# A change to a kernel

A Trainium2 kernel in raw Bass. Each change is traced through the code before it is run; then its result is given, and at the end why.

## The inputs

From the reference program:

~~~python
kernel_name = 'mk_adj_resnorm_d1_adj_r2_8bceb8'
_drawn_inputs = setup_inputs
def setup_inputs(seed: int=0):
    np.random.seed(seed)
    _w = jnp.asarray
    def _rec_inputs():
        import jax
        import jax.numpy as jnp
        _gk = jax.random.key(seed)
        x = -0.0004039 + 1 * jax.random.normal(jax.random.fold_in(_gk, 1), (32, 256, 384), jnp.float32)
        _a = jax.random.bernoulli(jax.random.fold_in(_gk, 2), 0.0625, (32, 256, 256))
        _af = _a.astype(jnp.float32)
        adj = _af
        return (x, adj)
    x, adj = _rec_inputs()
    def _L0_gnn_setup():
        import jax, jax.numpy as jnp
        import numpy as np
        B, S, H, L = (32, 256, 384, 2)
        def _layer_norm(z, a, b, eps=0.001):
            mu = jnp.mean(z, axis=-1, keepdims=True)
            sigma = jnp.std(z, axis=-1, keepdims=True, ddof=1)
            return (z - mu) / (sigma + eps) * a + b
        key = jax.random.key(seed)
        ks = jax.random.split(key, 6)
        hidden_state = jax.random.normal(ks[0], (B, S, H), dtype=jnp.float32)
        adjacency_matrix = (jax.random.uniform(ks[1], (B, S, S)) < 0.2).astype(jnp.float32)
        W_left = 0.05 * jax.random.normal(ks[2], (L, H, H), dtype=jnp.float32)
        W_right = 0.05 * jax.random.normal(ks[3], (L, H, H), dtype=jnp.float32)
        W_lin = 0.05 * jax.random.normal(ks[4], (L, H, H), dtype=jnp.float32)
        b_lin = jnp.zeros((L, H), dtype=jnp.float32)
        ln_a = jnp.ones((L, H), dtype=jnp.float32)
        ln_b = jnp.zeros((L, H), dtype=jnp.float32)
        return {'hidden_state': hidden_state, 'adjacency_matrix': adjacency_matrix, 'W_left': W_left, 'W_right': W_right, 'W_lin': W_lin, 'b_lin': b_lin, 'ln_a': ln_a, 'ln_b': ln_b}
    _L0_gnn_all = _L0_gnn_setup()
    _L0_gnn_in = {k: v for k, v in _L0_gnn_all.items() if k in ('W_left', 'W_right', 'W_lin', 'b_lin', 'ln_a', 'ln_b')}
    del _L0_gnn_all
    return {'x': x, 'adj': adj, 'L0_gnn_W_left': _L0_gnn_in['W_left'], 'L0_gnn_W_right': _L0_gnn_in['W_right'], 'L0_gnn_W_lin': _L0_gnn_in['W_lin'], 'L0_gnn_b_lin': _L0_gnn_in['b_lin'], 'L0_gnn_ln_a': _L0_gnn_in['ln_a'], 'L0_gnn_ln_b': _L0_gnn_in['ln_b']}
def setup_inputs(seed=0):
    import zlib
    import numpy as np
    out = dict(_drawn_inputs(seed))
    spreads = {'L0_gnn_b_lin': (0.0, 0.1), 'L0_gnn_ln_a': (1.0, 0.2), 'L0_gnn_ln_b': (0.0, 0.1)}
    factors = {}
    for name, (base, spread) in spreads.items():
        noise = np.random.default_rng([zlib.crc32(name.encode()), seed]).standard_normal(out[name].shape)
        drawn = base * np.exp(spread * noise) if base else spread * noise
        out[name] = jnp.asarray(drawn.astype(out[name].dtype))
    for name, factor in factors.items():
        out[name] = (out[name] * factor).astype(out[name].dtype)
    return out
~~~

## The kernel

This version passes the check below. Parts that the changes do not touch are left out, as marked.

~~~python
from contextlib import ExitStack
import concourse.bass as bass
from concourse import mybir
F32 = mybir.dt.float32
F32R = mybir.dt.float32r
ALU = mybir.AluOpType
ACT = mybir.ActivationFunctionType
P = 128
PAIR = 2
PHASES = 4
LN_EPS = 1e-3
SUM_EPS = 1e-10
OUT_EPS = 1e-5
PASSES = (("hi", "hi"), ("lo", "hi"), ("hi", "lo"))
class Slot:
    def __init__(self, pair, phase):
        self.pair, self.phase = pair, phase
        self.parity = phase % PAIR
        self.layer = phase // PAIR
        self.batch = pair * PAIR + self.parity
    @staticmethod
    def count(n):
        if isinstance(n, int):
            return max(n, 0)
        assert n.min_val > 0
        return n
    def shift(self, d):
        return Slot(self.pair + (self.phase + d) // PHASES, (self.phase + d) % PHASES)
    def done(self, per_slot, k):
        n = self.pair * (PHASES * per_slot) + (self.phase * per_slot + k)
        return self.count(n)
    def done_batch(self, per_batch, k):
        n = self.pair * (PAIR * per_batch) + (self.parity * per_batch + k)
        return self.count(n)
    def done_own(self, per, k):
        n = self.pair * per + k
        return self.count(n)
def build(nc, x, adj, w_left, w_right, w_lin, b_lin, ln_a, ln_b, out):
    B, S, H = x.shape
    L = w_left.shape[0]
    NS, NH = S // P, H // P
    assert S == 2 * P and H == 3 * P and L == 2 and B % PAIR == 0
    PAIRS = B // PAIR
# ... lines 44 to 49 stand in the diff
            return ctx.enter_context(nc.sbuf_tensor(name, shape, dt))
        def bank(name, shape):
            return ctx.enter_context(nc.psum_tensor(name, shape, F32))
        def sem(name):
            return ctx.enter_context(nc.semaphore(name))
        def parts(name, shape):
            return {"hi": sb(name + "_hi", shape, F32R), "lo": sb(name + "_lo", shape, F32R)}
        wr = parts("wr", [P, L, NH, H])
        wl = parts("wl", [P, L, NH, H])
        wt = parts("wt", [P, L, NH, H])
        w_stage = sb("w_stage", [P, 3, NH, H])
        b_row = sb("b_row", [P, L, H])
        a_row = sb("a_row", [P, H])
        c_row = sb("c_row", [P, H])
        a_col = sb("a_col", [P, NH])
        c_col = sb("c_col", [P, NH])
        ident = sb("ident", [P, P])
        later = sb("later", [P, NS, P])
# ... lines 68 to 76 stand in the diff
        hl = parts("hl", [P, PAIR, NS, HL])
        y = sb("y", [P, PAIR, NS, H])
        h_full = sb("h_full", [P, NH, S])
        g = parts("g", [P, NH, 2 * S])
        hl_full = sb("hl_full", [P, NS, H])
        masked = sb("masked", [P, NS, SCORES])
        expd = sb("expd", [P, NS, S])
        p_full = sb("p_full", [P, NS, S])
        pt = parts("pt", [P, NS, S])
        z = sb("z", [P, NS, H])
        stats = sb("stats", [P, NS, 6])
        moments = sb("moments", [P, NS, 2])
        sum_eps = sb("sum_eps", [P, NS])
        std = sb("std", [P, NS])
        denom = sb("denom", [P, NS])
        inv_std = sb("inv_std", [P, NS])
        shift = sb("shift", [P, NS])
        out_stats = sb("out_stats", [P, NS, 6])
        out_moments = sb("out_moments", [P, NS, 2])
        out_var = sb("out_var", [P, PAIR, NS])
        out_inv = sb("out_inv", [P, PAIR, NS])
        out_mean = sb("out_mean", [P, PAIR, NS])
        out_shift = sb("out_shift", [P, PAIR, NS])
        proj = [bank(f"proj{c}", [P, 2 * S]) for c in range(NH)]
        score = [bank(f"score{j}", [P, 2 * S]) for j in range(NS)]
        ctx_ps = bank("ctx_ps", [P, NS, 2 * S])
        tr = bank("tr", [P, 2 * S])
        tr_bank = [tr[:, 0:S], ctx_ps[:, 0, 0:S], ctx_ps[:, 1, 0:S]]
        lin_bank = [[score[1][:, 0:H], ctx_ps[:, 0, 0:H], ctx_ps[:, 1, 0:H]], [proj[c][:, 0:H] for c in range(NH)]]
        w_loaded = [[sem(f"w{l}{n}_loaded") for n in ("right", "left", "lin")] for l in range(L)]
# ... lines 107 to 115 stand in the diff
        ones_ready = sem("ones_ready")
        wt_done = sem("wt_done")
        wt_hi_ready = sem("wt_hi_ready")
# ... lines 119 to 126 stand in the diff
        g_hi_ready = sem("g_hi_ready")
        g_lo_ready = sem("g_lo_ready")
# ... lines 129 to 133 left out
        masked_ready = sem("masked_ready")
        summed_ready = sem("summed_ready")
        exp_ready = sem("exp_ready")
        p_full_ready = sem("p_full_ready")
# ... lines 138 to 142 left out
        moments_ready = sem("moments_ready")
        std_ready = sem("std_ready")
# ... lines 145 to 155 stand in the diff
        out_stats_ready = sem("out_stats_ready")
        out_moments_ready = sem("out_moments_ready")
# ... lines 158 to 160 left out
        out_ready = sem("out_ready")
        def element(dram, b):
# ... lines 163 to 168 stand in the diff
                    eng.to_reg(value)
        block = ctx.enter_context(nc.Block())
        def run_slots(eng, slot, first, last):
            first()
            for phase in (0, 1):
                slot(Slot(0, phase), at_start=(phase == 0), at_end=False)
            with eng.Fori(0, PAIRS - 1) as pair:
                for phase in (2, 3):
                    slot(Slot(pair, phase), at_start=False, at_end=False)
                for phase in (0, 1):
                    slot(Slot(pair + 1, phase), at_start=False, at_end=False)
            for phase in (2, 3):
                slot(Slot(PAIRS - 1, phase), at_start=False, at_end=(phase == 3))
            last()
# ... lines 183 to 201 stand in the diff
                             allow_slow_non_contiguous=True).then_inc(rows_loaded, 16)
                sp.dma_start(c_col[:, :], ln_b[0].rearrange("(k p) -> p k", p=P),
                             allow_slow_non_contiguous=True).then_inc(rows_loaded, 16)
                sp.dma_start(a_row[:, :], ln_a[1].partition_broadcast(P)).then_inc(rows_loaded, 16)
                sp.dma_start(c_row[:, :], ln_b[1].partition_broadcast(P)).then_inc(rows_loaded, 16)
                for n, w in enumerate((w_right, w_left)):
                    sp.wait_ge(w_lo_ready, (n + 1) * NH)
                    load_w(1, n, w)
                sp.wait_ge(wt_done, NH)
                load_w(1, 2, w_lin)
            def store(s):
# ... lines 213 to 243 stand in the diff
            sp.wait_ge(stored[0], 16 * PAIRS)
            sp.wait_ge(stored[1], 16 * (PAIRS - 1))
            sp.wait_ge(stored_half, 2 * 16)
        @block.tensor
        def _(pe):
            def transpose_lin(l, blocks):
# ... lines 250 to 256 stand in the diff
                        pe.wait_ge(g_lo_ready, k + 1)
                    for o in range(NH):
# ... lines 259 to 278 stand in the diff
                    pe.wait_ge(hl_full_ready, s.done(NS, c + 1 - NS))
                if s.phase == 1 and isinstance(s.pair, int):
                    pe.wait_ge(wt_lo_ready, NH + c + 1)
                for w, at in ((wr, 0), (wl, S)):
                    for k in range(NH):
                        for n, (a, b) in enumerate(PASSES):
                            if c == 0 and at == 0 and n == 0:
                                pe.wait_ge(ht_hi_ready, s.done(NH, k + 1))
                            if c == 0 and n < 2:
                                part_ready = w_hi_ready if a == "hi" else w_lo_ready
                                pe.wait_ge(part_ready, (2 * s.layer + at // S) * NH + k + 1)
                            if c == 0 and at == 0 and n == 2:
                                pe.wait_ge(ht_lo_ready, s.done(NH, k + 1))
                            last = nc.tensor.matmul(proj[c][:, at:at + S],
                                                    w[a][:, s.layer, k, c * P:(c + 1) * P],
                                                    ht[b][:, s.parity, k, :],
                                                    start=(k == 0 and n == 0), stop=(k == NH - 1 and n == 2))
                last.then_inc(g_done, 1)
            def linear(s, i):
                pe.wait_ge(g_lo_ready, s.done(NH, i + 1))
                for k in range(NH):
                    if i == 0:
                        pe.wait_ge(wt_lo_ready, NH * s.layer + k + 1)
                    for n, (a, b) in enumerate(PASSES):
                        last = nc.tensor.matmul(proj[i][:, 0:H], ht[a][:, s.parity, k, i * P:(i + 1) * P],
                                                wt[b][:, s.layer, k, :],
                                                start=(k == 0 and n == 0), stop=(k == NH - 1 and n == 2))
                last.then_inc(hl_done, 1)
# ... lines 307 to 313 stand in the diff
                        last = nc.tensor.matmul(score[j][:, 0:SCORES], ht[a][:, s.parity, k, j * P:(j + 1) * P],
                                                g[b][:, k, j * P:j * P + SCORES],
                                                start=(k == 0 and n == 0), stop=(k == NH - 1 and n == 2))
# ... lines 317 to 324 stand in the diff
                        q = i if j == 0 else 1 - i
                        for n, (a, b) in enumerate(PASSES):
                            wide = HL if b == "hi" else H
                            last = nc.tensor.matmul(ctx_ps[:, i, 0:wide], pt[a][:, j, q * P:(q + 1) * P],
                                                    hl[b][:, s.parity, j, 0:wide],
# ... lines 330 to 362 stand in the diff
                scores(s, 0)
                if at_start:
                    transpose_lin(1, (1, 2))
                scores(s, 1)
# ... lines 367 to 373 stand in the diff
        @block.scalar
        def _(act):
            def take_w(l, n):
                w = (wr, wl)[n]
                act.wait_ge(w_loaded[l][n], 16)
                for k in range(NH):
                    nc.scalar.copy(w["hi"][:, l, k], w_stage[:, n, k]).then_inc(w_hi_ready, 1)
            def take_lin(l, blocks):
                for k in blocks:
                    act.wait_ge(wt_done, NH * l + k + 1)
                    nc.scalar.copy(wt["hi"][:, l, k, :], lin_bank[l][k]).then_inc(wt_hi_ready, 1)
# ... lines 385 to 394 stand in the diff
                act.wait_ge(g_done, s.done(NH, c + 1))
                act.wait_ge(score_done, s.done(NS, 0))
                nc.scalar.copy(g["hi"][:, c, :], proj[c][:, :]).then_inc(g_hi_ready, 1)
            def take_hl(s, i):
                act.wait_ge(hl_full_ready, s.done(NS, i + 1))
                act.wait_ge(ctx_done, s.done(NS, -NS))
                nc.scalar.copy(hl["hi"][:, s.parity, i, 0:H], hl_full[:, i, :]).then_inc(hl_hi_ready, 1)
            def exponent(s, j):
                act.wait_ge(summed_ready, s.done(NS, j + 1))
                act.wait_ge(p_full_ready, s.done(NS, j + 1 - NS))
# ... lines 405 to 415 stand in the diff
                    act.wait_ge(scaled_ready, s.done_batch(NS, i + 1))
                    nc.scalar.activation(yi, yi, ACT.Relu).then_inc(rectified_ready, 1)
            def finish_block(s, i):
                nc.scalar.activation(y[:, s.parity, i, :], y[:, s.parity, i, :], ACT.Identity,
                                     bias=out_shift[:, s.parity, i:i + 1],
                                     scale=out_inv[:, s.parity, i:i + 1]).then_inc(out_ready, 1)
            def finish(s):
# ... lines 423 to 445 stand in the diff
                    take_w(1, 0)
                take_hl(s, 0)
                if not at_end:
                    take_h(nxt)
                if before.layer == 1 and not (isinstance(s.pair, int) and s.pair == 0):
                    finish(before)
# ... lines 452 to 459 stand in the diff
                if at_start:
                    take_lin(1, (1, 2))
# ... lines 462 to 472 stand in the diff
                act.wait_ge(out_ready, LAST.done_batch(NS, 1))
                act.dma_start(out[LAST.batch, 0:P], y[:, LAST.parity, 0]).then_inc(stored_half, 16)
            run_slots(act, slot, first, last)
        @block.vector
        def _(dve):
            def split_lin(l, blocks):
                for k in blocks:
# ... lines 480 to 485 stand in the diff
                    if s.layer == 1:
# ... lines 487 to 493 stand in the diff
                nc.vector.tensor_tensor(g["lo"][:, c, :], proj[c][:, :], g["hi"][:, c, :].bitcast(F32),
                                        ALU.subtract).then_inc(g_lo_ready, 1)
            def add_bias(s, i):
                dve.wait_ge(hl_done, s.done(NS, i + 1))
                dve.wait_ge(hl_lo_ready, s.done(NS, i + 1 - NS))
                nc.vector.tensor_tensor(hl_full[:, i, :], proj[i][:, 0:H], b_row[:, s.layer, :],
                                        ALU.add).then_inc(hl_full_ready, 1)
            def mask_scores(s, j):
                dve.wait_ge(score_done, s.done(NS, j + 1))
                dve.wait_ge(mask_ready, s.done_batch(1, 1))
                dve.wait_ge(exp_ready, s.done(NS, j + 1 - NS))
                nc.vector.tensor_tensor(masked[:, j, :], score[j][:, 0:SCORES], mask[:, s.parity, j, :],
                                        ALU.mult).then_inc(masked_ready, 1)
                dve.wait_ge(masked_ready, s.done(NS, j + 1))
                nc.vector.tensor_tensor(masked[:, j, 0:P], masked[:, j, 0:P], masked[:, j, 2 * P:3 * P],
                                        ALU.add).then_inc(summed_ready, 1)
            def weigh(s, j):
                dve.wait_ge(exp_ready, s.done(NS, j + 1))
                nc.vector.tensor_tensor(p_full[:, j, :], expd[:, j, :], adj_t[:, s.parity, j, :],
                                        ALU.mult).then_inc(p_full_ready, 1)
            def take_p(s, j):
                dve.wait_ge(p_full_ready, s.done(NS, j + 1))
                dve.wait_ge(ctx_done, s.done(NS, 0))
                nc.vector.tensor_copy(pt["hi"][:, j, :], p_full[:, j, :]).then_inc(p_hi_ready, 1)
            def split_p(s, j):
                dve.wait_ge(p_hi_ready, s.done(NS, j + 1))
                nc.vector.tensor_tensor(pt["lo"][:, j, :], p_full[:, j, :], pt["hi"][:, j, :].bitcast(F32),
                                        ALU.subtract).then_inc(p_lo_ready, 1)
            def norm_scalars(s):
                for i in range(NS):
                    dve.wait_ge(ctx_done, s.done(NS, i + 1))
                    nc.vector.bn_stats(stats[:, i, :], ctx_ps[:, i, 0:H]).then_inc(stats_ready, 1)
                    dve.wait_ge(stats_ready, s.done(NS, i + 1))
# ... lines 527 to 533 stand in the diff
                    dve.wait_ge(std_ready, s.done(NS, i + 1))
                    nc.vector.scalar_tensor_tensor(denom[:, i:i + 1], std[:, i:i + 1], DDOF, sum_eps[:, i:i + 1],
# ... lines 536 to 558 stand in the diff
            def out_variance(s):
                for i in range(NS):
                    nc.vector.bn_aggr(out_moments[:, i, :], out_stats[:, i, :]).then_inc(out_moments_ready, 1)
                dve.wait_ge(out_moments_ready, s.done_batch(NS, NS))
                nc.vector.tensor_scalar(out_var[:, s.parity, :], out_moments[:, :, 1], OUT_EPS, None,
                                        ALU.add).then_inc(out_var_ready, 1)
                nc.vector.tensor_copy(out_mean[:, s.parity, :], out_moments[:, :, 0]).then_inc(out_var_ready, 1)
            def out_scalars(s):
                dve.wait_ge(out_inv_ready, s.done_batch(1, 1))
                nc.vector.scalar_tensor_tensor(out_shift[:, s.parity, :], out_mean[:, s.parity, :], -1.0,
                                               out_inv[:, s.parity, :], ALU.mult,
# ... lines 570 to 576 stand in the diff
                    weigh(prev, 0)
                    take_p(prev, 0)
                    weigh(prev, 1)
# ... lines 580 to 606 stand in the diff
                if at_start:
                    split_lin(1, (0,))
                mask_scores(s, 0)
                if at_start:
                    split_lin(1, (1, 2))
            def first():
# ... lines 613 to 618 stand in the diff
                        dve.wait_ge(w_hi_ready, n * NH + k + 1)
                        nc.vector.tensor_tensor(w["lo"][:, 0, k], w_stage[:, n, k], w["hi"][:, 0, k].bitcast(F32),
                                                ALU.subtract).then_inc(w_lo_ready, 1)
            def last():
                before = LAST.shift(-1)
                mask_scores(LAST, 1)
                weigh(LAST, 0)
                take_p(LAST, 0)
                weigh(LAST, 1)
                split_p(LAST, 0)
                take_p(LAST, 1)
                split_p(LAST, 1)
                for i in range(NS):
                    measure(before, i)
                dve.wait_ge(out_stats_ready, before.done_batch(NS, NS))
# ... lines 634 to 652 stand in the diff
        @block.gpsimd
        def _(pool):
# ... lines 655 to 660 left out
            def out_deviation(s):
                pool.wait_ge(out_var_ready, s.done_batch(2, 2))
                nc.gpsimd.tensor_tensor(out_inv[:, s.parity, :], out_var[:, s.parity, :], neg_half[:, :],
                                        ALU.pow).then_inc(out_inv_ready, 1)
            def add_residual(s, i):
                yi = y[:, s.parity, i, :]
                pool.wait_ge(rectified_ready, s.done_batch(NS, i + 1))
                nc.gpsimd.tensor_tensor(yi, yi, x_res[:, s.parity, i, :], ALU.add).then_inc(resid_ready, 1)
            def split_hl(s, i):
                pool.wait_ge(hl_hi_ready, s.done(NS, i + 1))
                nc.gpsimd.tensor_tensor(hl["lo"][:, s.parity, i, 0:H], hl_full[:, i, :],
                                        hl["hi"][:, s.parity, i, 0:H].bitcast(F32),
# ... lines 673 to 699 stand in the diff
                            pool.wait_ge(w_hi_ready, (2 + n) * NH + k + 1)
                            nc.gpsimd.tensor_tensor(w["lo"][:, 1, k], w_stage[:, n, k],
                                                    w["hi"][:, 1, k].bitcast(F32),
                                                    ALU.subtract).then_inc(w_lo_ready, 1)
            def first():
                nc.gpsimd.memset(ident[:, :], 1.0).then_inc(ident_filled, 1)
                pool.wait_ge(ident_filled, 1)
                nc.gpsimd.affine_select(out=ident[:, :], in_=ident[:, :], pattern=[[-1, P]], compare_op=ALU.is_equal,
# ... lines 708 to 713 left out
                for j in range(NS):
# ... lines 715 to 717 left out
                    nc.gpsimd.affine_select(out=not_later[:, j, :], in_=not_later[:, j, :], pattern=[[-1, P]],
# ... lines 719 to 726 stand in the diff
            run_slots(pool, slot, first, last)
_INS = ["x", "adj", "L0_gnn_W_left", "L0_gnn_W_right", "L0_gnn_W_lin", "L0_gnn_b_lin", "L0_gnn_ln_a", "L0_gnn_ln_b"]
def kernel(**inputs):
# ... lines 730 to 735 left out
    for name in _INS:
        a = _np.ascontiguousarray(inputs[name])
        arrays[f"in_{name}"] = a
        args.append(nc.dram_tensor(f"in_{name}", a.shape, _mybir.dt.from_np(a.dtype), kind="ExternalInput").ap())
# ... lines 740 to 743 left out
~~~

## The check

Each version is built for the chip and then run in the instruction-level simulator with its race detector on. The run must end, and the outputs must be finite and agree with the reference within bounds. A version can fail by a data race, a semaphore race, a deadlock, NaN or inf, wrong values, a read of memory that it has not written, or a refusal by the build. The simulator fills memory that was never written with NaN and refuses most reads of bytes that still belong to an earlier tile. The race detector takes semaphore waits and drains, with what follows from them, as order. Queue order serves between TensorE's matmuls and transposes, except in the row-tile case below; on another engine it does not order a compute instruction's write after an earlier compute instruction's read, whatever the distance. It also counts as data races, when nothing orders them, two engines on one PSUM bank and 32-partition quadrant, reads included; two matmuls from different row tiles of one tiling mode into one bank and quadrant; and two Pool instructions in which different Q7 cores both read or both write the same 16 partitions, the cores being counted from each operand's start partition. A wait on an engine's compute instruction covers its earlier compute instructions. Most reads of SBUF or PSUM bytes last written under another tensor's name are refused, padding included.

## Change 1, to the kernel above

~~~diff
--- before.py
+++ after.py
@@ -44,6 +44,8 @@
     TEMPER = float(H) ** 0.5
     SCORES = 3 * P
     HL = H + 2
+    TILE = 32
+    QUARTERS = P // TILE
     DDOF = (H / (H - 1.0)) ** 0.5
     with ExitStack() as ctx:
         def sb(name, shape, dt=F32):
@@ -68,9 +70,11 @@
         not_later = sb("not_later", [P, NS, P])
         half = sb("half", [P, NS])
         neg_half = sb("neg_half", [P, NS])
-        x_stage = sb("x_stage", [P, PAIR, NS, H])
+        x_tiles = sb("x_tiles", [P, PAIR, NH, S])
+        x_t = sb("x_t", [P, PAIR, NH, S])
         x_res = sb("x_res", [P, PAIR, NS, H])
         adj_stage = sb("adj_stage", [P, PAIR, NS, S])
+        adj_tiles = sb("adj_tiles", [P, PAIR, NS, S])
         mask = sb("mask", [P, PAIR, NS, SCORES])
         adj_t = sb("adj_t", [P, PAIR, NS, S])
         ht = parts("ht", [P, PAIR, NH, S])
@@ -107,9 +111,11 @@
         rows_loaded = sem("rows_loaded")
         x_loaded = [sem(f"x_loaded{p}") for p in range(PAIR)]
         adj_loaded = [sem(f"adj_loaded{p}") for p in range(PAIR)]
-        x_copied = [sem(f"x_copied{p}") for p in range(PAIR)]
+        adj_tiles_loaded = [sem(f"adj_tiles_loaded{p}") for p in range(PAIR)]
+        x_res_loaded = [sem(f"x_res_loaded{p}") for p in range(PAIR)]
         stored = [sem(f"stored{p}") for p in range(PAIR)]
         stored_half = sem("stored_half")
+        last_y = sem("last_y")
         last_half_ready = sem("last_half_ready")
         consts_ready = sem("consts_ready")
         ident_filled = sem("ident_filled")
@@ -119,8 +125,6 @@
         wt_lo_ready = sem("wt_lo_ready")
         w_hi_ready = sem("w_hi_ready")
         w_lo_ready = sem("w_lo_ready")
-        transposed = sem("transposed")
-        h_full_ready = sem("h_full_ready")
         ht_hi_ready = sem("ht_hi_ready")
         ht_lo_ready = sem("ht_lo_ready")
         g_done = sem("g_done")
@@ -145,11 +149,13 @@
         denom_ready = sem("denom_ready")
         inv_ready = sem("inv_ready")
         shift_ready = sem("shift_ready")
-        adj_done = sem("adj_done")
+        normed_ready = sem("normed_ready")
+        x_t_ready = sem("x_t_ready")
         adj_t_ready = sem("adj_t_ready")
         mask_ready = sem("mask_ready")
-        z_ready = sem("z_ready")
-        centred_ready = sem("centred_ready")
+        transposed = sem("transposed")
+        h_full_ready = sem("h_full_ready")
+        weighted_ready = sem("weighted_ready")
         scaled_ready = sem("scaled_ready")
         rectified_ready = sem("rectified_ready")
         resid_ready = sem("resid_ready")
@@ -163,6 +169,12 @@
             size = dram.shape[1] * dram.shape[2]
             flat = dram.rearrange("b s h -> (b s h)")[bass.ds(b * size, size)]
             return flat.rearrange("(n p h) -> p n h", p=P, h=dram.shape[2])
+        def tiles(dram, b, to, quarter):
+            size = dram.shape[1] * dram.shape[2]
+            flat = dram.rearrange("b s h -> (b s h)")[bass.ds(b * size, size)]
+            rows = flat.rearrange("(t r k q c) -> q r k t c", r=TILE, q=QUARTERS, c=TILE, k=dram.shape[2] // P)
+            return (to[quarter * TILE:(quarter + 1) * TILE].rearrange("r k (t c) -> r k t c", c=TILE),
+                    rows[quarter])
         def ahead(eng, dram, b, *counts):
             for value in (b * (dram.shape[1] * dram.shape[2] * 4), *counts):
                 if not isinstance(value, int):
@@ -183,19 +195,22 @@
         LAST = Slot(PAIRS - 1, PHASES - 1)
         @block.sync
         def _(sp):
-            def load_x(b):
-                sp.dma_start(x_stage[:, b], element(x, b)).then_inc(x_loaded[b], 16)
-            def load_adj(b):
-                sp.dma_start(adj_stage[:, b], element(adj, b)).then_inc(adj_loaded[b], 16)
+            def load_x(b, p):
+                for quarter in range(QUARTERS):
+                    sp.dma_start(*tiles(x, b, x_tiles[:, p], quarter)).then_inc(x_loaded[p], 16)
+            def load_adj(b, p):
+                for quarter in range(QUARTERS):
+                    sp.dma_start(*tiles(adj, b, adj_tiles[:, p], quarter)).then_inc(adj_tiles_loaded[p], 16)
+                sp.dma_start(adj_stage[:, p], element(adj, b)).then_inc(adj_loaded[p], 16)
             def load_w(l, n, w):
                 sp.dma_start(w_stage[:, n], w[l].rearrange("(k p) h -> p k h", p=P)).then_inc(w_loaded[l][n], 16)
             def first():
-                load_x(0)
+                load_x(0, 0)
                 load_w(0, 1, w_left)
                 load_w(0, 2, w_lin)
-                load_adj(0)
-                load_x(1)
-                load_adj(1)
+                load_adj(0, 0)
+                load_x(1, 1)
+                load_adj(1, 1)
                 for l in range(L):
                     sp.dma_start(b_row[:, l, :], b_lin[l].partition_broadcast(P)).then_inc(rows_loaded, 16)
                 sp.dma_start(a_col[:, :], ln_a[0].rearrange("(k p) -> p k", p=P),
@@ -213,31 +228,29 @@
                 ahead(sp, out, s.batch, s.done_batch(NS, NS))
                 sp.wait_ge(out_ready, s.done_batch(NS, NS))
                 sp.dma_start(element(out, s.batch), y[:, s.parity]).then_inc(stored[s.parity], 16)
-            def put_by(s, more):
-                p = s.parity
-                if more:
-                    ahead(sp, x, s.batch + PAIR, s.done_own(16, 0), s.done_own(16, 16), s.done(NH, NH),
-                          s.done_batch(1, 1))
-                    ahead(sp, adj, s.batch + PAIR)
-                sp.wait_ge(x_loaded[p], s.done_own(16, 16))
-                sp.wait_ge(stored[p], s.done_own(16, 0))
-                sp.dma_start(x_res[:, p], x_stage[:, p]).then_inc(x_copied[p], 16)
-                if more:
-                    sp.wait_ge(x_copied[p], s.done_own(16, 16))
-                    sp.wait_ge(transposed, s.done(NH, NH))
-                    sp.wait_ge(mask_ready, s.done_batch(1, 1))
-                    sp.dma_start(x_stage[:, p], element(x, s.batch + PAIR)).then_inc(x_loaded[p], 16)
-                    sp.dma_start(adj_stage[:, p], element(adj, s.batch + PAIR)).then_inc(adj_loaded[p], 16)
+            def load_residual(s):
+                ahead(sp, x, s.batch, s.done_own(16, 0))
+                sp.wait_ge(stored[s.parity], s.done_own(16, 0))
+                sp.dma_start(x_res[:, s.parity], element(x, s.batch)).then_inc(x_res_loaded[s.parity], 16)
+            def load_next(s):
+                ahead(sp, x, s.batch + PAIR, s.done_batch(1, 1))
+                ahead(sp, adj, s.batch + PAIR)
+                sp.wait_ge(x_t_ready, s.done_batch(1, 1))
+                sp.wait_ge(mask_ready, s.done_batch(1, 1))
+                load_x(s.batch + PAIR, s.parity)
+                load_adj(s.batch + PAIR, s.parity)
             first()
             for phase in (0, 1):
-                put_by(Slot(0, phase), True)
+                load_next(Slot(0, phase))
+                load_residual(Slot(0, phase))
             with sp.Fori(0, PAIRS - 2) as pair:
                 for phase in (0, 1):
+                    load_next(Slot(pair + 1, phase))
                     store(Slot(pair, phase))
-                    put_by(Slot(pair + 1, phase), True)
+                    load_residual(Slot(pair + 1, phase))
             for phase in (0, 1):
                 store(Slot(PAIRS - 2, phase))
-                put_by(Slot(PAIRS - 1, phase), False)
+                load_residual(Slot(PAIRS - 1, phase))
             store(LAST.shift(-1))
             sp.wait_ge(last_half_ready, 1)
             sp.dma_start(out[LAST.batch, P:S], y[:, LAST.parity, 1]).then_inc(stored_half, 16)
@@ -250,7 +263,7 @@
                 pe.wait_ge(w_loaded[l][2], 16)
                 for k in blocks:
                     if l == 0:
-                        pe.wait_ge(ht_lo_ready, k + 1)
+                        pass
                     elif k < NS:
                         pe.wait_ge(hl_full_ready, k + 1)
                     else:
@@ -259,20 +272,13 @@
                         last = nc.tensor.transpose(lin_bank[l][k][:, o * P:(o + 1) * P],
                                                    w_stage[:, 2, o, k * P:(k + 1) * P], ident[:, :])
                     last.then_inc(wt_done, 1)
-            def transpose_h(s):
-                if s.layer == 0:
-                    pe.wait_ge(x_loaded[s.parity], s.done_own(16, 16))
-                    pe.wait_ge(centred_ready, s.done_batch(NS, -NS))
-                    src = x_stage[:, s.parity]
-                else:
-                    pe.wait_ge(z_ready, s.done_batch(NS, NS))
-                    src = z
+            def transpose_z(s):
+                pe.wait_ge(normed_ready, s.shift(-2).done(NS, NS))
+                pe.wait_ge(h_full_ready, s.done_batch(NH, 1 - NH))
                 for k in range(NH):
-                    if k == 0:
-                        pe.wait_ge(ht_lo_ready, s.done(NH, 1 - NH))
                     for i in range(NS):
                         last = nc.tensor.transpose(tr_bank[k][:, i * P:(i + 1) * P],
-                                                   src[:, i, k * P:(k + 1) * P], ident[:, :])
+                                                   z[:, i, k * P:(k + 1) * P], ident[:, :])
                     last.then_inc(transposed, 1)
             def project(s, c):
                 if c < NS:
@@ -307,7 +313,6 @@
             def scores(s, j):
                 if j == 0:
                     pe.wait_ge(g_lo_ready, s.done(NH, NH))
-                    pe.wait_ge(adj_t_ready, s.done_batch(1, 1))
                 pe.wait_ge(masked_ready, s.done(NS, j + 1 - NS))
                 for k in range(NH):
                     for n, (a, b) in enumerate(PASSES):
@@ -317,8 +322,10 @@
                 last.then_inc(score_done, 1)
             def context(s):
                 pe.wait_ge(hl_lo_ready, s.done(NS, NS))
-                if s is not LAST:
-                    pe.wait_ge(ht_lo_ready, s.done(NH, 2 * NH))
+                pe.wait_ge(normed_ready, s.done(NS, 0))
+                nxt = s.shift(1)
+                if s is not LAST and nxt.layer == 1:
+                    pe.wait_ge(h_full_ready, nxt.done_batch(NH, NH))
                 for j in range(NS):
                     pe.wait_ge(p_lo_ready, s.done(NS, j + 1))
                     for i in range(NS):
@@ -330,33 +337,18 @@
                                                     start=(j == 0 and n == 0), stop=(j == NS - 1 and n == 2))
                         if j == NS - 1:
                             last.then_inc(ctx_done, 1)
-            def transpose_adj(s):
-                pe.wait_ge(adj_loaded[s.parity], s.done_own(16, 16))
-                if isinstance(s.pair, int) and s.pair == 0:
-                    pe.wait_ge(adj_t_ready, s.done_batch(1, 0))
-                else:
-                    pe.wait_ge(masked_ready, s.done(NS, -NS - 1))
-                for j in range(NS):
-                    for n in range(NS):
-                        i = n if j == 0 else 1 - n
-                        last = nc.tensor.transpose(score[0][:, (2 * j + n) * P:(2 * j + n + 1) * P],
-                                                   adj_stage[:, s.parity, i, j * P:(j + 1) * P], ident[:, :])
-                last.then_inc(adj_done, 1)
             def slot(s, at_start, at_end):
                 prev, nxt = s.shift(-1), s.shift(1)
                 project(s, 0)
                 project(s, 1)
                 if at_start:
-                    transpose_adj(s)
                     transpose_lin(0, range(NH))
                 if not at_start:
                     context(prev)
-                if not at_end and nxt.layer == 0:
-                    transpose_adj(nxt)
                 project(s, 2)
                 linear(s, 0)
-                if not at_end:
-                    transpose_h(nxt)
+                if not at_end and nxt.layer == 1:
+                    transpose_z(nxt)
                 linear(s, 1)
                 if at_start:
                     transpose_lin(1, (0,))
@@ -367,7 +359,6 @@
             def first():
                 pe.wait_ge(consts_ready, 1)
                 pe.wait_ge(ones_ready, PAIR * NS)
-                transpose_h(Slot(0, 0))
             def last():
                 context(LAST)
             run_slots(pe, slot, first, last)
@@ -385,10 +376,11 @@
             def take_h(s):
                 act.wait_ge(score_done, s.done(NS, -NS))
                 for k in range(NH):
-                    act.wait_ge(transposed, s.done(NH, k + 1))
                     if s.layer == 0:
-                        nc.scalar.copy(ht["hi"][:, s.parity, k, :], tr_bank[k]).then_inc(ht_hi_ready, 1)
+                        act.wait_ge(x_t_ready, s.done_batch(1, 1))
+                        nc.scalar.copy(ht["hi"][:, s.parity, k, :], x_t[:, s.parity, k, :]).then_inc(ht_hi_ready, 1)
                     else:
+                        act.wait_ge(transposed, s.done_batch(NH, k + 1))
                         nc.scalar.activation(h_full[:, k, :], tr_bank[k], ACT.Relu, bias=c_col[:, k:k + 1],
                                              scale=a_col[:, k:k + 1]).then_inc(h_full_ready, 1)
             def take_g(s, c):
@@ -405,11 +397,15 @@
                 nc.scalar.activation(expd[:, j, :], masked[:, j, 0:S], ACT.Exp,
                                      scale=1.0 / TEMPER).then_inc(exp_ready, 1)
             def normalise(s):
-                for i in range(NS):
-                    act.wait_ge(shift_ready, s.done_batch(NS, i + 1))
-                    act.wait_ge(transposed, s.done(NH, 2 * NH))
-                    nc.scalar.activation(z[:, i, :], ctx_ps[:, i, 0:H], ACT.Identity, bias=shift[:, i:i + 1],
-                                         scale=inv_std[:, i:i + 1]).then_inc(z_ready, 1)
+                if s.layer == 0:
+                    act.wait_ge(transposed, s.done_batch(NH, 0))
+                else:
+                    act.wait_ge(x_res_loaded[s.parity], s.done_own(16, 16))
+                for i in range(NS):
+                    act.wait_ge(shift_ready, s.done(NS, i + 1))
+                    nc.scalar.activation(z[:, i, :] if s.layer == 0 else y[:, s.parity, i, :], ctx_ps[:, i, 0:H],
+                                         ACT.Identity, bias=shift[:, i:i + 1],
+                                         scale=inv_std[:, i:i + 1]).then_inc(normed_ready, 1)
             def rectify(s):
                 for i in range(NS):
                     yi = y[:, s.parity, i, :]
@@ -423,23 +419,17 @@
                 act.wait_ge(out_shift_ready, s.done_batch(1, 1))
                 for i in range(NS):
                     finish_block(s, i)
-            def take_adj(s):
-                act.wait_ge(adj_done, s.done_batch(1, 1))
-                act.wait_ge(p_full_ready, s.done(NS, -NS))
-                nc.scalar.copy(adj_t[:, s.parity],
-                               score[0][:, :].rearrange("p (j q) -> p j q", j=NS)).then_inc(adj_t_ready, 1)
             def slot(s, at_start, at_end):
                 prev, before, nxt = s.shift(-1), s.shift(-2), s.shift(1)
                 if not at_start:
                     exponent(prev, 1)
                 take_g(s, 0)
-                if at_start:
-                    take_adj(s)
+                if before.layer == 1 and not (isinstance(s.pair, int) and s.pair == 0):
+                    rectify(before)
+                if at_start:
                     take_lin(0, range(NH))
                 take_g(s, 1)
-                if not at_end and nxt.layer == 0:
-                    take_adj(nxt)
-                if not at_start and prev.layer == 0:
+                if not at_start:
                     normalise(prev)
                 take_g(s, 2)
                 if at_start:
@@ -452,8 +442,6 @@
                 if at_start:
                     take_w(1, 1)
                 take_hl(s, 1)
-                if not at_start and prev.layer == 1:
-                    rectify(prev)
                 if at_start:
                     take_lin(1, (0,))
                 exponent(s, 0)
@@ -462,11 +450,14 @@
                     act.wait_ge(rows_loaded, 6 * 16)
             def first():
                 act.dma_start(w_stage[:, 0], w_right[0].rearrange("(k p) h -> p k h", p=P)).then_inc(w_loaded[0][0], 16)
+                for quarter in range(NS, QUARTERS):
+                    act.dma_start(*tiles(x, 0, x_tiles[:, 0], quarter)).then_inc(x_loaded[0], 16)
                 take_h(Slot(0, 0))
                 for n in range(2):
                     take_w(0, n)
             def last():
                 exponent(LAST, 1)
+                rectify(LAST.shift(-1))
                 finish(LAST.shift(-1))
                 act.wait_ge(out_shift_ready, LAST.done_batch(1, 1))
                 finish_block(LAST, 0)
@@ -480,6 +471,17 @@
                     dve.wait_ge(wt_hi_ready, NH * l + k + 1)
                     nc.vector.tensor_tensor(wt["lo"][:, l, k, :], lin_bank[l][k], wt["hi"][:, l, k, :].bitcast(F32),
                                             ALU.subtract).then_inc(wt_lo_ready, 1)
+            def transpose_x(s):
+                dve.wait_ge(x_loaded[s.parity], s.done_own(16 * QUARTERS, 16 * QUARTERS))
+                nc.vector.transpose(x_t[:, s.parity].rearrange("p k s -> p (k s)"),
+                                    x_tiles[:, s.parity].rearrange("p k s -> p (k s)")).then_inc(x_t_ready, 1)
+            def transpose_adj(s):
+                dve.wait_ge(adj_tiles_loaded[s.parity], s.done_own(16 * QUARTERS, 16 * QUARTERS))
+                for j in range(NS):
+                    for n in range(NS):
+                        i = n if j == 0 else 1 - n
+                        nc.vector.transpose(adj_t[:, s.parity, j, n * P:(n + 1) * P],
+                                            adj_tiles[:, s.parity, j, i * P:(i + 1) * P]).then_inc(adj_t_ready, 1)
             def split_h(s):
                 for k in range(NH):
                     hi, lo = (ht[a][:, s.parity, k, :] for a in ("hi", "lo"))
@@ -487,7 +489,7 @@
                         dve.wait_ge(h_full_ready, s.done_batch(NH, k + 1))
                         nc.vector.tensor_copy(hi, h_full[:, k, :]).then_inc(ht_hi_ready, 1)
                     dve.wait_ge(ht_hi_ready, s.done(NH, k + 1))
-                    nc.vector.tensor_tensor(lo, h_full[:, k, :] if s.layer else tr_bank[k], hi.bitcast(F32),
+                    nc.vector.tensor_tensor(lo, h_full[:, k, :] if s.layer else x_t[:, s.parity, k, :], hi.bitcast(F32),
                                             ALU.subtract).then_inc(ht_lo_ready, 1)
             def split_g(s, c):
                 dve.wait_ge(g_hi_ready, s.done(NH, c + 1))
@@ -527,7 +529,7 @@
                     nc.vector.tensor_scalar(sum_eps[:, i:i + 1], ctx_ps[:, i, H:H + 1], LN_EPS, LN_EPS * SUM_EPS,
                                             ALU.mult, ALU.add).then_inc(sum_ready, 1)
                     nc.vector.bn_aggr(moments[:, i, :], stats[:, i, :]).then_inc(moments_ready, 1)
-                if s.layer == 1:
+                if s is LAST:
                     centre(s)
                 for i in range(NS):
                     dve.wait_ge(sum_ready, s.done(NS, i + 1))
@@ -536,23 +538,30 @@
                                                    ALU.mult, ALU.add).then_inc(denom_ready, 1)
                     dve.wait_ge(denom_ready, s.done(NS, i + 1))
                     nc.vector.reciprocal(inv_std[:, i:i + 1], denom[:, i:i + 1]).then_inc(inv_ready, 1)
-                    if s.layer == 0:
+                    if s is not LAST:
                         dve.wait_ge(inv_ready, s.done(NS, i + 1))
                         nc.vector.scalar_tensor_tensor(shift[:, i:i + 1], moments[:, i, 0:1], -1.0,
                                                        inv_std[:, i:i + 1], ALU.mult,
                                                        ALU.mult).then_inc(shift_ready, 1)
             def centre(s):
                 dve.wait_ge(moments_ready, s.done(NS, NS))
-                dve.wait_ge(x_copied[s.parity], s.done_own(16, 16))
+                dve.wait_ge(x_res_loaded[s.parity], s.done_own(16, 16))
                 for i in range(NS):
                     nc.vector.scalar_tensor_tensor(y[:, s.parity, i, :], ctx_ps[:, i, 0:H], moments[:, i, 0:1],
-                                                   a_row[:, :], ALU.subtract, ALU.mult).then_inc(centred_ready, 1)
-            def scale(s, i):
-                yi = y[:, s.parity, i, :]
-                dve.wait_ge(inv_ready, s.done(NS, i + 1))
-                dve.wait_ge(centred_ready, s.done_batch(NS, i + 1))
-                nc.vector.scalar_tensor_tensor(yi, yi, inv_std[:, i:i + 1], c_row[:, :], ALU.mult,
-                                               ALU.add).then_inc(scaled_ready, 1)
+                                                   a_row[:, :], ALU.subtract, ALU.mult).then_inc(last_y, 1)
+            def scale(s):
+                for i in range(NS):
+                    yi = y[:, s.parity, i, :]
+                    dve.wait_ge(inv_ready, s.done(NS, i + 1))
+                    dve.wait_ge(last_y, i + 1)
+                    nc.vector.scalar_tensor_tensor(yi, yi, inv_std[:, i:i + 1], c_row[:, :], ALU.mult,
+                                                   ALU.add).then_inc(last_y, 1)
+            def add_residual(s):
+                for i in range(NS):
+                    yi = y[:, s.parity, i, :]
+                    dve.wait_ge(last_y, NS + i + 1)
+                    nc.vector.scalar_tensor_tensor(yi, yi, 0.0, x_res[:, s.parity, i, :], ALU.max,
+                                                   ALU.add).then_inc(resid_ready, 1)
             def measure(s, i):
                 dve.wait_ge(resid_ready, s.done_batch(NS, i + 1))
                 nc.vector.bn_stats(out_stats[:, i, :], y[:, s.parity, i, :]).then_inc(out_stats_ready, 1)
@@ -570,7 +579,6 @@
                                                ALU.mult).then_inc(out_shift_ready, 1)
             def slot(s, at_start, at_end):
                 prev, before, nxt = s.shift(-1), s.shift(-2), s.shift(1)
-                output = not at_start and prev.layer == 1
                 output_before = before.layer == 1 and not (isinstance(s.pair, int) and s.pair == 0)
                 if not at_start:
                     mask_scores(prev, 1)
@@ -580,27 +588,33 @@
                     split_p(prev, 0)
                     take_p(prev, 1)
                     split_p(prev, 1)
+                split_g(s, 0)
+                if at_start:
+                    split_lin(0, range(NH))
+                if s.layer == 0:
+                    transpose_adj(s)
                 if output_before:
-                    measure(before, 0)
-                    measure(before, 1)
+                    for i in range(NS):
+                        measure(before, i)
                     dve.wait_ge(out_stats_ready, before.done_batch(NS, NS))
-                split_g(s, 0)
+                split_g(s, 1)
                 if output_before:
                     out_variance(before)
-                if at_start:
-                    split_lin(0, range(NH))
-                split_g(s, 1)
                 if not at_start:
                     norm_scalars(prev)
+                if at_start:
+                    transpose_x(nxt)
                 split_g(s, 2)
                 if output_before:
                     out_scalars(before)
-                if output:
-                    scale(prev, 0)
-                    scale(prev, 1)
+                more = s.phase == PAIR and not (isinstance(s.pair, int) and s.pair == PAIRS - 1)
+                if more:
+                    transpose_x(s.shift(2))
                 if at_start:
                     dve.wait_ge(rows_loaded, 6 * 16)
                 add_bias(s, 0)
+                if more:
+                    transpose_x(s.shift(3))
                 if not at_end:
                     split_h(nxt)
                 add_bias(s, 1)
@@ -613,6 +627,7 @@
                 ones = [hl["hi"][:, p, i, H:HL].bitcast(F32) for p in range(PAIR) for i in range(NS)]
                 for t in ones:
                     nc.vector.memset(t, 1.0).then_inc(ones_ready, 1)
+                transpose_x(Slot(0, 0))
                 split_h(Slot(0, 0))
                 for n, w in enumerate((wr, wl)):
                     for k in range(NH):
@@ -634,19 +649,15 @@
                 out_variance(before)
                 norm_scalars(LAST)
                 out_scalars(before)
-                for i in range(NS):
-                    scale(LAST, i)
-                for i in range(NS):
-                    yi = y[:, LAST.parity, i, :]
-                    dve.wait_ge(scaled_ready, LAST.done_batch(NS, i + 1))
-                    nc.vector.scalar_tensor_tensor(yi, yi, 0.0, x_res[:, LAST.parity, i, :], ALU.max,
-                                                   ALU.add).then_inc(resid_ready, 1)
+                scale(LAST)
+                add_residual(LAST)
                 for i in range(NS):
                     measure(LAST, i)
                 dve.wait_ge(out_stats_ready, LAST.done_batch(NS, NS))
                 out_variance(LAST)
                 out_scalars(LAST)
                 dve.wait_ge(out_shift_ready, LAST.done_batch(1, 1))
+                yi = y[:, LAST.parity, 1, :]
                 nc.vector.tensor_scalar(yi, yi, out_inv[:, LAST.parity, 1:2], out_shift[:, LAST.parity, 1:2],
                                         ALU.mult, ALU.add).then_inc(last_half_ready, 1)
             run_slots(dve, slot, first, last)
@@ -673,27 +684,36 @@
                                         ALU.subtract).then_inc(hl_lo_ready, 1)
             def make_mask(s):
                 m, a, at = mask[:, s.parity], adj_stage[:, s.parity], adj_t[:, s.parity]
-                pool.wait_ge(adj_t_ready, s.done_batch(1, 1))
+                pool.wait_ge(adj_t_ready, s.done_batch(4, 4))
+                pool.wait_ge(adj_loaded[s.parity], s.done_own(16, 16))
                 pool.wait_ge(masked_ready, s.done(NS, -NS))
                 diagonal = a.rearrange("p n (m q) -> p (n m) q", q=P)[:, 0::NS + 1, :]
                 nc.gpsimd.tensor_tensor(m[:, :, 0:P], diagonal, later[:, :, :], ALU.mult)
                 nc.gpsimd.tensor_tensor(m[:, :, 2 * P:3 * P], at[:, :, 0:P], not_later[:, :, :], ALU.mult)
                 nc.gpsimd.tensor_copy(m[:, 0, P:2 * P], a[:, 0, P:2 * P])
                 nc.gpsimd.tensor_copy(m[:, 1, P:2 * P], at[:, 1, P:2 * P]).then_inc(mask_ready, 1)
+            def scale(s, i):
+                yi = y[:, s.parity, i, :]
+                pool.wait_ge(normed_ready, s.done(NS, i + 1))
+                nc.gpsimd.tensor_tensor(yi, yi, a_row[:, :], ALU.mult).then_inc(weighted_ready, 1)
+                pool.wait_ge(weighted_ready, s.done_batch(NS, i + 1))
+                nc.gpsimd.tensor_tensor(yi, yi, c_row[:, :], ALU.add).then_inc(scaled_ready, 1)
             def slot(s, at_start, at_end):
-                prev, nxt = s.shift(-1), s.shift(1)
-                before = s.shift(-2)
-                if before.layer == 1 and not (isinstance(s.pair, int) and s.pair == 0):
+                prev, before = s.shift(-1), s.shift(-2)
+                output = not at_start and prev.layer == 1
+                output_before = before.layer == 1 and not (isinstance(s.pair, int) and s.pair == 0)
+                if output_before:
+                    for i in range(NS):
+                        add_residual(before, i)
                     out_deviation(before)
                 if not at_start:
                     deviation(prev)
-                if not at_end and nxt.layer == 0:
-                    make_mask(nxt)
+                if s.layer == 0:
+                    make_mask(s)
                 for i in range(NS):
                     split_hl(s, i)
-                if not at_start and prev.layer == 1:
-                    for i in range(NS):
-                        add_residual(prev, i)
+                    if output:
+                        scale(prev, i)
                 if at_start:
                     for n, w in enumerate((wr, wl)):
                         for k in range(NH):
@@ -719,8 +739,9 @@
                                             compare_op=ALU.is_ge, fill=0.0, base=0,
                                             channel_multiplier=1).then_inc(consts_ready, 1)
                 pool.wait_ge(consts_ready, 1 + 2 * NS)
-                make_mask(Slot(0, 0))
             def last():
+                for i in range(NS):
+                    add_residual(LAST.shift(-1), i)
                 out_deviation(LAST.shift(-1))
                 deviation(LAST)
                 out_deviation(LAST)
~~~

### Trace

1. Hunks in order.
 - Constants `TILE`=32 and `QUARTERS`=4.
 - `x_stage` becomes `x_tiles`; `x_t` and `adj_tiles` are added.
 - Semaphores: `adj_tiles_loaded`, `x_res_loaded`, `last_y`, `normed_ready`, `x_t_ready` and `weighted_ready` come in; `x_copied`, `adj_done`, `z_ready` and `centred_ready` go.
 - New helper `tiles`.
 - SP: `load_x` and `load_adj` in quarters, `load_residual`, `load_next`.
 - PE: `transpose_h` shrinks to `transpose_z`; `transpose_adj` leaves PE; waits in `scores` and `context` change.
 - ACT: `take_h` reads `x_t`; `normalise` serves both layers; `rectify` moves one slot later; `take_adj` goes; `first` gains two x loads.
 - DVE: `transpose_x`, `transpose_adj`, a reordered slot, a rewritten tail.
 - Pool: `scale` arrives, `add_residual` moves one slot later, `make_mask(s)` moves.

2. Space. Growth is `x_t` at 2·3·256·4 = 6144 bytes and `adj_tiles` at 2·2·256·4 = 4096 bytes per partition. The printed tensors sum to about 178 thousand bytes, and the Trainium skill's SBUF page gives about 208 KiB usable. Space is not at issue.

3. Layout of `tiles`. For x, flat `(t r k q c)` has t=8, r=32, k=3, q=4, c=32. So `x_tiles[32q+r, k, 32t+c] = x[32t+r, 128k+32q+c]`. The Vector engine page says its transpose works in independent 32×32 blocks, so `x_t[32q+c, k, 32t+r]` receives that value, which is x transposed. For adj, k=2, and the `i = n if j == 0 else 1 - n` order matches the removed PE code. The values are right once all four quarters have landed. Each DMA side has dims [32,3,8,32], with the partition in dim 0 only.

4. Who fills `x_tiles[:, 0]` first? SP `first` calls `load_x(0, 0)`, whose loop is `for quarter in range(QUARTERS)`. That issues quarters 0, 1, 2, 3 into partitions 0–31, 32–63, 64–95 and 96–127, each with `.then_inc(x_loaded[p], 16)`.
 ACT `first` issues `for quarter in range(NS, QUARTERS): act.dma_start(*tiles(x, 0, x_tiles[:, 0], quarter)).then_inc(x_loaded[0], 16)`. NS=2, so these are quarters 2 and 3, in partitions 64–95 and 96–127 again.
 Does anything narrow the SP loop for batch 0? `load_x` takes only `(b, p)`, and its range is fixed at 4. Quarters 2 and 3 of `x_tiles[:, 0]` are therefore written twice, from two issuing engines.

5. Is there an order between the two writers? SP reaches `load_x(0, 0)` as its first work. ACT reaches its loop after one `dma_start` of `w_right`, with no `wait_ge` before it. Neither queue waits on the other. The DMA page of the Trainium skill says that nothing orders DMAs across engines and that only a completion semaphore does. So two unordered DMA writes hit the same SBUF bytes, on every schedule. Equal data does not supply an order.

6. Effect on the reader. `transpose_x(Slot(0, 0))` waits `x_loaded[0]` ≥ `done_own(64, 64)` = 64. Six DMAs raise the count to 96, so 64 may be reached by many mixes, for example SP quarters 0, 1, 2 with ACT quarter 2, while quarter 3 is still in flight. The DVE read then has no order against the remaining writes. This is also a wait that different increments can meet.
 Middle trip: `load_next(Slot(0, 0))` adds 64, making 160, while the wait for pair 1 is 128. The count stays 32 ahead, so that wait may pass with two quarters of the new batch still missing. The same surplus runs through pair 15, where the wait is 1024 of 1056. Parity 1 has only SP's four loads and stays exact.

7. `load_next` against readers: it waits `x_t_ready` and `mask_ready` at pair+1. `make_mask` waits `adj_t_ready` at four per batch, so both `adj_tiles` and `adj_stage` have been consumed before reload. Batches reach (PAIRS-2)+1 = PAIRS-1, within bounds.

8. `x_t` reuse: `transpose_x(s.shift(2))` at phase 2 overwrites parity 0. Earlier readers are ACT `take_h` and DVE `split_h`. Their `ht_hi_ready` and `ht_lo_ready` are waited on by PE `project`, whose `g_done` ACT `take_g` awaits before raising `g_hi_ready`, which DVE `split_g` awaits before this point. The chain closes for phases 0 and 1.

9. `ctx_ps` and `tr_bank`: `transpose_z` waits `normed_ready` through slot s-2, so ACT's read of `ctx_ps` is finished. `context` waits `h_full_ready` for the next layer-1 slot before rewriting the bank, which covers ACT's read of the transposes. At slot 0, `transpose_lin(0, …)` uses `score[1]` and `ctx_ps` before any context; `linear` waits `wt_lo_ready` before they are reused. Ordered.

10. `y` and `x_res`: layer-1 `normalise` waits `x_res_loaded`, which SP issues only after `stored` of the former pair, so the output store has read `y` before it is overwritten. Pool `scale` waits `normed_ready` and `weighted_ready`; ACT `rectify` waits `scaled_ready`; Pool `add_residual` waits `rectified_ready`. LAST takes the separate `last_y` path with counts 1–2, then 3–4.

11. Could the waits form a cycle? In slot s, ACT `rectify(before)` follows `take_g(s, 0)` and needs only the former slot's Pool `scale`. Pool `add_residual(before)` needs that, DVE `measure` needs Pool, and `deviation(prev)` comes after on Pool while `norm_scalars(prev)` follows `measure` on DVE. No cycle. The dynamic counts, such as `done_batch(NH, 0)` at phase 1, have a minimum of 3, above zero.

12. Weighing. The rest of the change closes as far as the printed lines go. The double load of quarters 2 and 3 of `x_tiles[:, 0]` is certain and sits in the first instructions of two queues. The overlapping unordered writes are met before DVE's wait at 64, so a data race ranks above the ambiguous semaphore count that comes with it. The forecast is a data race, with a semaphore race on `x_loaded[0]` as the near alternative.

Verdict before the run: it fails with a data race (chance of passing: 4 in 100).

### Result

The version failed with a data race.

~~~text
RaceCondition: Single-core race (core 0)
WRITE(x_tiles) without proper synchronization with prior op WRITE(x_tiles) that updates x_loaded0 to 48, but this WRITE only waited on x_loaded0 >= 0. Both are SDMA packets (numbered per (queue, engine) ring, over the whole run, in the order their producers registered them): prior is packets on HWDGE queue of Activation (qActDynamicHW) engines 0,1,2,3,4,5,6,7,8,9,10,11,12,13,14,15 (#1 on engine 0); current is packets on HWDGE queue of SP (qSPDynamicHW) engines 0,1,2,3,4,5,6,7,8,9,10,11,12,13,14,15 (#2 on engine 0): different DMA queues, and nothing but a waited semaphore orders packets across  [cut]
Prior Instruction I-1495 : ACT DMACopy out=[dt.float32@x_tiles_set+98304:[[1536, 32], [32, 24], [1, 32]]] in=[dt.float32@in_x_set+64:[[128, 96], [12288, 8], [1, 32]]] queue=qActDynamicHW mode=Copy oob_is_err=True cce_op=AluOpType.bypass single_packet=False ant_dge_precooked=False  update:S[x_loaded0]+=16
Current Instruction I-54 :  SP DMACopy out=[dt.float32@x_tiles_set+98304:[[1536, 32], [32, 24], [1, 32]]] in=[dt.float32@in_x_set+64:[[128, 96], [12288, 8], [1, 32]]] queue=qSPDynamicHW mode=Copy oob_is_err=True cce_op=AluOpType.bypass single_packet=False ant_dge_precooked=False  update:S[x_loaded0]+=16
Prior Instruction Traceback:
  File
~~~

## Trying a fix

Step 4 found this fault: both queues write quarter 2, whose offset 98304 is 64 rows of 1536 (partition 64, source offset 64), and quarter 3 likewise. The message is cut. SP's first load must leave both to ACT, which also keeps x_loaded0 at 64 per batch.

~~~diff
--- before.py
+++ after.py
@@ -196,6 +196,6 @@
         @block.sync
         def _(sp):
-            def load_x(b, p):
-                for quarter in range(QUARTERS):
+            def load_x(b, p, quarters=range(QUARTERS)):
+                for quarter in quarters:
                     sp.dma_start(*tiles(x, b, x_tiles[:, p], quarter)).then_inc(x_loaded[p], 16)
             def load_adj(b, p):
@@ -206,5 +206,5 @@
                 sp.dma_start(w_stage[:, n], w[l].rearrange("(k p) h -> p k h", p=P)).then_inc(w_loaded[l][n], 16)
             def first():
-                load_x(0, 0)
+                load_x(0, 0, range(NS))
                 load_w(0, 1, w_left)
                 load_w(0, 2, w_lin)
~~~

SP now writes quarters 0 and 1 of `x_tiles[:, 0]`, ACT quarters 2 and 3, on disjoint partitions. Four DMAs of 16 make exactly 64, so `transpose_x` waits for all of them whatever their order, and each later batch again adds 64. Reloads follow `x_t_ready`. No space or wait is added. The remaining risk is a fault elsewhere in this large change that the early stop hid; the printed chains for `y`, `z` and `adj_t` appear closed. Chance of passing: 87 in 100.

The patched version passed the check.

The pass confirms that giving each first-batch quarter one writer removes the reported race; the patched version was not run on a chip. The patch cures the fault. It adds no wait and keeps the split of the first x load between SP and ACT. The try's "SP's first load must leave both to ACT" is too strong: dropping ACT's two loads would also leave one writer, but would undo that part of the change.

## Why change 1 failed

The DMA page of the Trainium skill gives the rule: nothing orders DMAs across the engines, and the order that a kernel can make is a wait on the completion semaphore of the earlier DMA. Two DMA writes to the same bytes from different queues need that order even where the data is equal. Before the change, `load_x(0)` on SP was the only load of the first batch of `x` into its stage, in one DMA, so the tile had one writer.

A chip could be harmed too (not run): with a surplus in `x_loaded[0]`, the wait in `transpose_x` can pass before a quarter has landed.

The trace in hindsight. The forecast was right, by the right cause: steps 4 and 5 decided it. The result settles the double write. Step 6's count also holds by the code, but the run stopped at the write pair, so that second fault was not run; the patched version lacks it, its first load adding exactly 64.

Step 7 is false in "at pair+1": `done_batch(1, 1)` gives 2·pair + parity + 1. It is also false in "Batches reach (PAIRS-2)+1 = PAIRS-1": that is the pair index, 15, and the batches reach 31. The bound it closes still holds.

Step 3's dims [32,3,8,32] are those of the x loads only; the adjacency tile loads have [32,2,8,32]. Step 11's minimum of 3 is true of the count it names but not of the dynamic counts in general: `transpose_z`'s `done_batch(NH, 1 - NH)` at phase 3 has a minimum of 1, which is still above zero.

To carry over. When part of a tiled load moves to a second DMA queue, list the tiles that each queue issues. Check that no tile has two writers without a semaphore wait between them. Check also that the reader's count can be met only once every load that it needs has landed; a load issued twice breaks this.
